# A change to a kernel

A Trainium2 kernel in Tile. Each change is traced through the code before it is run; then its result is given, and at the end why.

## The inputs

From the reference program:

~~~python
kernel_name = 'mk_decoder_postln_d1_seqx_r8_9e42a9'
~~~

The reference program's inputs, by name, type and shape:

~~~text
x: float32 [8, 128, 512]
ctx_4096: float32 [8, 128, 512]
L0_attn_scales_q: float32 [4, 4096]
L0_attn_scales_k: float32 [4, 1024]
L0_attn_scales_v: float32 [4, 1024]
L0_attn_scales_o: float32 [32, 512]
L0_attn_qw_q: int32 [512, 4096]
L0_attn_qw_k: int32 [512, 1024]
L0_attn_qw_v: int32 [512, 1024]
L0_attn_qw_o: int32 [4096, 512]
L0_xattn_Wq: float32 [512, 512]
L0_xattn_bq: float32 [512]
L0_xattn_Wk: float32 [512, 512]
L0_xattn_bk: float32 [512]
L0_xattn_Wv: float32 [512, 512]
L0_xattn_bv: float32 [512]
L0_ffn_weight: float32 [512, 512]
L0_ffn_lora_A: float32 [8, 512, 16]
L0_ffn_lora_B: float32 [8, 16, 512]
L0_ffn_gw1: float32 [32, 512]
L0_ffn_gb1: float32 [32]
L0_ffn_ln_gamma: float32 [32]
L0_ffn_ln_beta: float32 [32]
L0_ffn_gw2: float32 [8, 32]
L0_ffn_gb2: float32 [8]
~~~

## The kernel

This version passes the check below. Parts that the changes do not touch are left out, as marked.

~~~python
import math
from contextlib import ExitStack
import concourse.bass as bass
import concourse.tile as tile
from concourse import mybir
from concourse.bass import ts
from concourse.masks import make_causal_mask, make_identity
from concourse._compat import with_exitstack
F32 = mybir.dt.float32
F32R = mybir.dt.float32r
BF16 = mybir.dt.bfloat16
I32 = mybir.dt.int32
AF = mybir.ActivationFunctionType
ALU = mybir.AluOpType
AX = mybir.AxisListType
PSUM = bass.MemoryType.PSUM
P = 128
B, S, D = 8, 128, 512
N = B * S
KT = D // P
NH, NKV, HD = 32, 8, 128
REP = NH // NKV
COLS = (REP + 2) * HD
ZERO = 8.0
XH, XD = 16, 32
NE, R, TOPK = 8, 16, 2
GH = 4 * NE
FW = D + NE * R + GH
CAPACITY = int(3.0 * N / NE)
ALPHA = 1.0 / R
EPS = 1e-5
NEG = -1e30
HALF = 4
HN = HALF * S
LOAD = 10
OTHERS = {mybir.EngineType.DVE, mybir.EngineType.Activation, mybir.EngineType.Pool}
ORDERED = OTHERS | {mybir.EngineType.PE}
LEAD = 2
PROBS_AT = (24, 28)
AHEAD = 12
O_AT = (11, 13, 23, 25)
W_AT = (16, 17, 18, 23)
X_AT = (14, 15, 16, 17)
RAMP = 11
XL_ON = 'gvgv'
VALUES_FIRST = 12
VALUES_AT = (3, 3, 3, 3, 3, 3, 2)
SCORE_BANKS = ('sc', 'tr', 'av', 'po', 'proj', 'proj')
EARLY_AT = 8
POPS = 2
LATE_GROUPS = (4, 4)
SUM_ORDER = (0, 1, 2)
DIRECT = (6,)
FACTORS_AT = (1, 2)
WEIGH0_ON = 'vvgg'
WEIGH1_ON = 'vvgg'
LADD_AT = 4
GSUM_ON = 'g'
AV_SEQ = 'LAHXfNEJBWWhhGffKkfkMPWW'
GATES = ((0, 4, 'av'), (4, 2, 'sc'), (6, 1, 'po'), (7, 1, 'tr'))
GATE_IN = 5
LATE_SOFT = 6
EVACUATE = (5, 6, 7)
EVACUATE_ON = 'a'
LAST = (4, 5, 3, 0, 1, 2, 6, 7)
AGAIN = ((0, 'po'), (1, 'av'), (2, 'tr'))
END_SEQ = 'XefNPgfoTEfhGfOTfcfhusCwppsUfUFFwpDUfFDrFDrFDrFDFDFDD'
SOFT_ON = 'v'
LOW_TURNS = ((0, 4, 'tr'), (4, 4, 'av'))
SPREADS = ((4, 2, 'v'), (0, 4, 'g'), (6, 2, 'g'))
WEIGHT_TURNS = ((0, 2, 'po'), (2, 4, 'av'), (6, 2, 'tr'))
APPLY_ON = 'ppppppav'
WEIGH_ON = 'vvgg'
FIRST_WEIGHED = (2, 0, 3, 1)
SEQUENCE = 'TppApOVpOpOp'
WINDOW = (8, 7, 6, 3)
D_PL = 2
D_CL = 3
D_EXP = 3
D_NORM = 6
D_COS = 4
D_SIN = 10
D_Q = 10
D_ACC = 0
D_STAT = 3
D_POW = 3
D_APPLY = 8
D_W = 6
D_OH = 3
D_OL = 6
D_VT = 6
S_PL = 3
S_CL = 5
S_EXP = 3
S_NORM = 7
S_COS = 3
S_SIN = 10
S_Q = 10
S_ACC = 0
S_W = 6
S_OH = 3
S_OL = 8
S_VT = 6
S_LOAD = 11
STARTING = 1
DELAYS = {
    "pl": (S_PL, D_PL),
    "cl": (S_CL, D_CL),
    "exp": (S_EXP, D_EXP),
    "norm": (S_NORM, D_NORM),
    "cos": (S_COS, D_COS),
    "sin": (S_SIN, D_SIN),
    "q": (S_Q, D_Q),
    "acc": (S_ACC, D_ACC),
    "w": (S_W, D_W),
    "oh": (S_OH, D_OH),
    "ol": (S_OL, D_OL),
    "vt": (S_VT, D_VT),
    "load": (S_LOAD, LOAD),
}
FC = 'vvvvvvvvvv'
FQ = 'vgggvggggv'
FS = 'gvvvvvvvvv'
FO = 'gggg'
W0_ON = 'ggvgvgv'
W0_AT = (1, 2, 3, 6, 7)
XL0_ON = 'vvvg'
FIRST_ON = {"cos": FC, "q": FQ, "sin": FS, "ol": FO}
THEN_ON = {"cos": "v", "q": "g", "sin": "g", "ol": "g"}
BANKS = {"proj": 4, "sc": 1, "tr": 1, "av": 1, "po": 1}
def f32(ap):
    return ap.bitcast(F32)
@with_exitstack
def decoder_kernel(ctx: ExitStack, tc: tile.TileContext, a: dict, out: bass.AP):
    nc = tc.nc
    const = ctx.enter_context(tc.tile_pool(name="const", bufs=1))
    stat = ctx.enter_context(tc.tile_pool(name="stat", bufs=4))
    banks = ctx.enter_context(tc.tile_pool(name="banks", bufs=1, space=PSUM))
    def bank(tag, name, shape=(P, 512)):
        return banks.tile(
            list(shape), F32, tag=tag, name=name, bufs=BANKS[tag]
        )
    def pool(name, side="left", bufs=1):
        cm = tc.tile_pool(name=name, bufs=bufs, side=side)
        return cm, cm.__enter__()
    def close(cm):
        cm.__exit__(None, None, None)
    ident = const.tile([P, P], F32, name="ident")
    make_identity(nc, ident)
    acc = const.tile([P, B, D], F32, name="acc")
    first = stat.tile([P, 1], F32, tag="first", name="first", bufs=1)
    causal = const.tile([P, P], BF16, name="causal")
    tables = const.tile([P, 4, S], F32, name="tables")
    cos_t = {m: tables[:, i, :] for i, m in enumerate("kq")}
    sin_t = {m: tables[:, 2 + i, :] for i, m in enumerate("kq")}
    scales = const.tile([P, NKV, REP + 2, KT], F32, name="scales")
    minus_half = const.tile([P, 1], F32, name="minus_half")
    nc.gpsimd.memset(minus_half[:], -0.5)
    row0 = acc[0:1].rearrange("p b d -> p (b d)")
    one_row = row0[:, KT * COLS : KT * COLS + P]
    nc.gpsimd.memset(one_row, 1.0)
    nc.scalar.activation(first[:], minus_half[:], AF.Exp)
    def split(hi, lo, src, lo_engine=None):
        nc.scalar.copy(hi, src)
        (lo_engine or nc.vector).tensor_tensor(lo, src, f32(hi), ALU.subtract)
    def split2(hi, lo, src, n=1):
        nc.scalar.copy(hi, src)
        later(n, lambda: nc.vector.tensor_tensor(lo, src, f32(hi), ALU.subtract))
    def statistics(x, name, wait=0, aggregations=None):
        st = stat.tile([P, 6], F32, tag="bn", name=f"bn_{name}")
        nc.vector.bn_stats(st[:], x)
        mv = stat.tile([P, 2], F32, tag="mv", name=f"mv_{name}")
        rstd = stat.tile([P, 1], F32, tag="rstd", name=f"rstd_{name}")
        def aggregate():
            nc.vector.bn_aggr(mv[:], st[:])
            nc.vector.tensor_scalar(rstd[:], mv[:, 1:2], EPS, None, ALU.add)
        def power():
            nc.gpsimd.tensor_tensor(rstd[:], rstd[:], minus_half[:], ALU.pow)
        if aggregations is None:
            aggregate()
        else:
            aggregations.append(aggregate)
        if aggregations is None:
            later(wait, power)
        else:
            aggregations.append(power)
        return mv, rstd
    def normalised(x, name):
        st = stat.tile([P, 6], F32, tag="bn", name=f"bn_{name}")
        nc.vector.bn_stats(st[:], x)
        mv = stat.tile([P, 2], F32, tag="mv", name=f"mv_{name}")
        nc.vector.bn_aggr(mv[:], st[:])
        rstd = stat.tile([P, 1], F32, tag="rstd", name=f"rstd_{name}")
        nc.vector.tensor_scalar(rstd[:], mv[:, 1:2], EPS, None, ALU.add)
        nc.gpsimd.tensor_tensor(rstd[:], rstd[:], minus_half[:], ALU.pow)
        nmr = stat.tile([P, 1], F32, tag="nmr", name=f"nmr_{name}")
        nc.gpsimd.tensor_scalar(nmr[:], mv[:, 0:1], rstd[:], -1.0, ALU.mult, ALU.mult)
        return lambda: nc.scalar.activation(x, x, AF.Identity, scale=rstd[:], bias=nmr[:])
    def layernorm(dst, t, tag, wait=0):
        mv, rstd = statistics(acc[:, t, :], f"{tag}{t}", wait)
        return lambda: nc.vector.tensor_scalar(dst, acc[:, t, :], mv[:, 0:1], rstd[:], ALU.subtract, ALU.mult)
    delayed, slot, starting, instance = [], [0], [True], {}
    def later(n, f, projects=False):
        if slot[0] == 0 or n == 0:
            return f()
        delayed.append((slot[0] + n, f, projects))
    def delay(name):
        return DELAYS[name][0 if starting[0] else 1]
    def engine(name):
        n = instance[name] = instance.get(name, -1) + 1
        first = FIRST_ON[name]
        return nc.vector if (first[n] if n < len(first) else THEN_ON[name]) == "v" else nc.gpsimd
    def tick():
        slot[0] += 1
        due = sorted((d for d in delayed if d[0] <= slot[0]), key=lambda d: d[0])
        delayed[:] = [d for d in delayed if d[0] > slot[0]]
        for d in due:
            d[1]()
    def flush(of=(False, True)):
        while any(d[2] in of for d in delayed):
            d = min((d for d in delayed if d[2] in of), key=lambda d: d[0])
            delayed.remove(d)
            d[1]()
    att_cm, att = pool("att")
    proj_cm, proj = pool("proj", "right")
    xp_cm, xp = pool("xp", "right")
    xh = xp.tile([P, KT, N], F32R, name="xh")
    xl = xp.tile([P, KT, N], F32R, name="xl")
    def load_qkv(g, w, kt):
        raw = proj.tile([P, COLS], I32, tag="raw", name=f"raw{g}_{kt}", bufs=3)
        nc.sync.dma_start(raw[:], a["qkv"][g, kt])
        for i in range(2):
            c = ts(i, COLS // 2)
            later(delay("load") + delay("w") * i, lambda c=c: nc.scalar.activation(w[:, kt, c], raw[:, c], AF.Copy, bias=-ZERO), True)
    def load_o(g, woh, wol, i):
        raw = proj.tile([P, D], I32, tag="oraw", name=f"oraw{g}_{i}", bufs=2)
        sc = proj.tile([P, D], F32, tag="osc", name=f"osc{g}_{i}", bufs=2)
        nc.sync.dma_start(raw[:], a["qw_o"][ts(g * REP + i, P), :])
        nc.sync.dma_start(sc[:], a["scales_o"][g * REP + i, :].partition_broadcast(P))
        w = proj.tile([P, D], F32, tag="ow", name=f"ow{g}_{i}", bufs=2)
        hi, lo = woh[:, i, :], wol[:, i, :]
        later(delay("load"), lambda: nc.vector.scalar_tensor_tensor(w[:], raw[:], ZERO, sc[:], ALU.subtract, ALU.mult), True)
        later(delay("load") + delay("oh"), lambda: nc.scalar.copy(hi, w[:]), True)
        later(delay("load") + delay("ol"), lambda: engine("ol").tensor_tensor(lo, w[:], f32(hi), ALU.subtract), True)
    def projection(g, hf, w, j, dst, then=None):
        n = f"{g}_{hf}_{j}"
        parts = []
        def whole(kt):
            if kt == 0:
                parts.append(bank("proj", f"ps{n}"))
            for i, (y, x) in enumerate(((w[:, kt, ts(j, HD)], xh), (w0_low(j)[:, kt, :], xh), (w[:, kt, ts(j, HD)], xl))):
                nc.tensor.matmul(
                    parts[0][:], y, x[:, kt, ts(hf, HN)], start=(kt == 0 and i == 0), stop=(kt == KT - 1 and i == 2)
                )
            if kt == KT - 1:
                nc.scalar.copy(dst, parts[0][:])
                if then:
                    then()
        if g == 0:
            return [lambda kt=kt: whole(kt) for kt in range(KT)]
        def group(kt):
            ps = bank("proj", f"ps{n}_{kt}")
            for i, x in enumerate((xh, xl)):
                nc.tensor.matmul(
                    ps[:], w[:, kt, ts(j, HD)], x[:, kt, ts(hf, HN)], start=(i == 0), stop=(i == 1)
                )
            sc = scales[:, g, j, kt : kt + 1]
            if kt == 0:
                p = proj.tile([P, HN], F32, tag="part", name=f"part{n}", bufs=4)
                nc.scalar.activation(p[:], ps[:], AF.Copy, scale=sc)
                parts.append(p)
            else:
                to = dst if kt == KT - 1 else parts[0][:]
                nc.vector.scalar_tensor_tensor(to, ps[:], sc, parts[0][:], ALU.mult, ALU.add)
            if kt == KT - 1 and then:
                then()
        return [lambda kt=kt: group(kt) for kt in range(KT)]
    def table(x):
        return x.unsqueeze(1).to_broadcast([P, HALF, S])
    def seqs(x):
        return x.rearrange("p (b s) -> p b s", b=HALF)
    def roped(g, hf, w, j, dst, m):
        n = f"{g}_{hf}_{j}"
        h = HD // 2
        x = proj.tile([P, HN], F32, tag="x", name=f"x{n}", bufs=3)
        def rope():
            sw = proj.tile([P, HN], F32, tag="sw", name=f"sw{n}", bufs=3)
            nc.sync.dma_start(sw[0:h], x[h:P])
            nc.sync.dma_start(sw[h:P], x[0:h])
            t = proj.tile([P, HN], F32, tag="t", name=f"t{n}", bufs=2)
            later(delay("cos"), lambda: engine("cos").tensor_tensor(seqs(t[:]), seqs(x[:]), table(cos_t[m]), ALU.mult), True)
            later(delay("sin"), lambda: engine("sin").tensor_tensor(seqs(sw[:]), seqs(sw[:]), table(sin_t[m]), ALU.mult), True)
            later(delay("q"), lambda: engine("q").tensor_tensor(dst, t[:], sw[:], ALU.add), True)
        return projection(g, hf, w, j, x[:], rope)
    def values(g, hf, w, vh, vl):
        n = f"{g}_{hf}"
        x = proj.tile([P, HN], F32, tag="x", name=f"xv{n}", bufs=3)
        def turn():
            tr = bank("tr", f"trv{n}", (P, HALF, HD))
            for t in range(HALF):
                nc.tensor.transpose(tr[:, t, :], x[:, ts(t, S)], ident[:])
            split2(vh[:], vl[:], tr[:])
        return projection(g, hf, w, REP + 1, x[:], lambda: later(delay("vt"), turn, True))
    def projections(g, hf, w, wo):
        n = f"{g}_{hf}"
        q = att.tile([P, REP, HN], F32, tag="q", name=f"q{n}", bufs=2)
        k = att.tile([P, HN], F32, tag="k", name=f"k{n}", bufs=2)
        vh = att.tile([P, HALF, HD], F32R, tag="vh", name=f"vh{n}", bufs=2)
        vl = att.tile([P, HALF, HD], F32R, tag="vl", name=f"vl{n}", bufs=2)
        units = roped(g, hf, w, REP, k[:], "k")
        for r in (REP - 1, *range(REP - 1)):
            units += roped(g, hf, w, r, q[:, r, :], "q")
        units += values(g, hf, w, vh, vl)
        return {"q": q, "k": k, "vh": vh, "vl": vl, "wo": wo}, units
    def attention_probs(g, b, t):
# ... lines 316 to 319 left out
        nmx = stat.tile([P, REP], F32, tag="nmx", name=f"nmx{n}")
        p = att.tile([P, REP, S], F32, tag="p", name=f"p{n}", bufs=LEAD + 1)
        for r in range(REP):
            nc.vector.tensor_tensor_reduce(
                out=p[:, r, :], in0=sc[:, r, :], in1=causal[:], scale=-1.0, scalar=3e38,
                op0=ALU.add, op1=ALU.min, accum_out=nmx[:, r : r + 1],
            )
        den = stat.tile([P, REP], F32, tag="den", name=f"den{n}")
        rden = stat.tile([P, REP], F32, tag="rden", name=f"rden{n}")
        def exponentials():
            for r in range(REP):
                nc.scalar.activation(
                    p[:, r, :], p[:, r, :], AF.Exp, scale=-1.0, bias=nmx[:, r : r + 1],
                    accum_out=den[:, r : r + 1],
                )
        def normalise():
            nc.vector.reciprocal(rden[:], den[:])
            nc.gpsimd.tensor_tensor(p[:], p[:], rden[:].unsqueeze(2).to_broadcast([P, REP, S]), ALU.mult)
        later(delay("exp"), exponentials)
        later(delay("norm"), normalise)
        return p
    def attention_turn(g, b, p):
        n = f"{g}_{b}"
        tr = bank("tr", f"tr{n}", (P, REP, S))
        for r in range(REP):
            nc.tensor.transpose(tr[:, r, :], p[:, r, :], ident[:])
        ph = att.tile([P, REP, S], F32R, tag="ph", name=f"ph{n}", bufs=2)
        pl = att.tile([P, REP, S], F32R, tag="pl", name=f"pl{n}", bufs=2)
        split2(ph[:], pl[:], tr[:], delay("pl"))
        return ph, pl
    def attention_values(g, b, t, ph, pl):
        j, n = b % HALF, f"{g}_{b}"
        av = bank("av", f"av{n}", (P, REP, S))
        terms = ((t["vh"], ph), (t["vl"], ph), (t["vh"], pl))
        for i, (v, pt) in enumerate(terms):
            nc.tensor.matmul(av[:], v[:, j, :], pt[:], start=(i == 0), stop=(i == 2))
        ch = att.tile([P, REP, S], F32R, tag="ch", name=f"ch{n}", bufs=2)
        cl = att.tile([P, REP, S], F32R, tag="cl", name=f"cl{n}", bufs=2)
        split2(ch[:], cl[:], av[:], delay("cl"))
        return ch, cl
    def attention_out(g, b, t, ch, cl):
        woh, wol = t["wo"]
        po = []
        def part(i, c, w):
# ... lines 364 to 369 left out
            if i == 2:
                later(delay("acc"), lambda: nc.vector.tensor_tensor(acc[:, b, :], acc[:, b, :], po[0][:], ALU.add))
                if g == NKV - 1:
                    n = delay("acc") + D_STAT
                    def normalise():
                        later(D_APPLY, layernorm(acc[:, b, :], b, "a", D_POW))
                    later(n, normalise)
        return [lambda i=i, c=c, w=w: part(i, c, w) for i, (c, w) in enumerate(((ch, woh), (ch, wol), (cl, woh)))]
    def new_qkv(g):
        return proj.tile([P, KT, COLS], F32R, tag="w", name=f"w{g}", bufs=2)
    def new_o(g):
        return tuple(att.tile([P, REP, D], F32R, tag=f"wo{m}", name=f"wo{m}{g}", bufs=2) for m in "hl")
    w, wo = new_qkv(0), new_o(0)
    wraw = proj.tile([P, KT, COLS], I32, tag="w", name="wraw", bufs=2)
    xraw = [
        att.tile([P, KT, HN], F32, tag=tag, name=f"xraw{hf}", bufs=2) for hf, tag in enumerate(("q", "woh"))
# ... lines 386 to 388 left out
    def load_x(hf, k):
        nc.sync.dma_start(xraw[hf][:, ts(k, 2), :], xview[:, ts(k, 2), ts(hf, HN)])
    def split_x(hf, kt):
        split(xh[:, kt, ts(hf, HN)], xl[:, kt, ts(hf, HN)], xraw[hf][:, kt, :], nc.gpsimd if (XL0_ON, XL_ON)[hf][kt] == "g" else None)
    w0_q = att.tile([P, REP, D], F32R, tag="wol", name="w0_q", bufs=2)
    w0_kv = proj.tile([P, KT, 2 * HD], F32R, name="w0_kv")
    def w0_low(j):
        return w0_q[:, :, ts(j, HD)] if j < REP else w0_kv[:, :, ts(j - REP, HD)]
    PIECES = [(slice(2 * i, 2 * i + 2), REP - 1, 2) for i in range(2)]
# ... lines 398 to 402 left out
    def load_w0(n):
        kts, j, m = PIECES[n]
        c = slice(j * HD, (j + m) * HD)
        nc.sync.dma_start(wraw[:, kts, c], wview[0][:, kts, c])
    def piece(x, n):
        return x.rearrange("p (k c) -> p k c", c=PIECES[n][2] * HD)
    def spread(n, tag):
        ps = bank(tag, f"spread{n}")[:, : sizes[n]]
        nc.tensor.matmul(ps, one_row, spread_w0[:1, starts[n] : starts[n + 1]], start=True, stop=True)
        return piece(ps, n)
    def load_spread(n0, n1):
        c = slice(starts[n0], starts[n1])
        nc.sync.dma_start(spread_w0[:, c], a["scales_first"][0, c].partition_broadcast(P))
    def scale_w0(n, scs):
        kts, j, m = PIECES[n]
        c = slice(j * HD, (j + m) * HD)
        x = piece(proj.tile([P, HN], F32, tag="part", name=f"scaled{n}", bufs=4)[:, : sizes[n]], n)
        nc.vector.scalar_tensor_tensor(x, wraw[:, kts, c], ZERO, scs, ALU.subtract, ALU.mult)
        nc.scalar.copy(w[:, kts, c], x)
        e = nc.vector if W0_ON[n] == "v" else nc.gpsimd
        if j + m <= REP:
            e.tensor_tensor(w0_q[:, kts, c], x, f32(w[:, kts, c]), ALU.subtract)
# ... lines 425 to 436 left out
    causal32 = proj.tile([P, P], F32, tag="x", name="causal32", bufs=3)
    make_causal_mask(nc, causal32, NEG)
    nc.vector.tensor_copy(causal[:], causal32[:])
    gw2 = const.tile([GH + 1, NE], F32, name="gw2")
    xb = {m: const.tile([P, KT], F32, name=f"xb{m}") for m in "kq"}
    rows = {"gb1": const.tile([P, GH], F32, name="row_gb1")}
    columns = {m: const.tile([GH, 1], F32, name=f"column_{m}") for m in ("gamma", "beta")}
    def load_small():
        nc.sync.dma_start(gw2[:], a["gw2T"])
        for m in "kq":
            nc.sync.dma_start(xb[m][:], a[f"b{m}T"])
        for m in columns:
            nc.sync.dma_start(columns[m][:], a[m])
        nc.sync.dma_start(rows["gb1"][:], a["gb1"].partition_broadcast(P))
    late, values_late = [], []
    xk = {"w": {}}
    def stage(m, tag):
        raw = xk["raw" + m] = att.tile([P, KT, D], F32, tag=tag, name=f"xwraw{m}", bufs=2)
        nc.sync.dma_start(raw[:], a[f"W{m}T"].rearrange("(k p) n -> p k n", p=P))
    def weights(m, work, n):
        w = xk["w"][m] = {p: work.tile([P, KT, D], F32R, tag=f"xw{m}{p}", name=f"xw{m}{p}") for p in "hl"}
        for kt in range(KT):
            c = w["h"][:, kt, :], w["l"][:, kt, :], xk["raw" + m][:, kt, :], nc.gpsimd
            later(n + 4 * kt, lambda c=c: split(*c))
    def open_keys():
        close(xp_cm)
        xk["wcm"], work = pool("xwk")
        weights("k", work, 2)
        raw = xk["ctx0"] = att.tile([P, KT, HN], F32, tag="q", name="ctxraw0", bufs=2)
        nc.sync.dma_start(raw[:], a["ctxT"].rearrange("(k p) n -> p k n", p=P)[:, :, ts(0, HN)])
    def open_cross():
        close(proj_cm)
        xk["kvcm"], kv = pool("xkv", "right")
        xk["kT"] = [kv.tile([P, KT, HN], F32, tag=f"kT{hf}", name=f"xkT{hf}") for hf in range(1)]
        raw = xk["ctx1"] = kv.tile([P, KT, HN], F32, tag="kT1", name="ctxraw1")
        nc.sync.dma_start(raw[:], a["ctxT"].rearrange("(k p) n -> p k n", p=P)[:, :, ts(1, HN)])
        bv_raw = att.tile([P, HN], F32, tag="k", name="bv_raw", bufs=2)[:2, :]
        nc.sync.dma_start(bv_raw, a["bv"].partition_broadcast(2))
        bias = kv.tile([2, D], F32R, name="bv_rows")
        both = kv.tile([2, P], F32R, name="both_rows")
        xk["cm"], work = pool("xwork", "right")
        c = xk["c"] = {
            m: [work.tile([P, HALF, KT, S], F32R, tag=f"c{m}{hf}", name=f"ctx{m}{hf}") for hf in range(2)] for m in "hl"
        }
        w = xk["w"]
        def bias_rows():
            nc.scalar.activation(both[:], ident[:2, :], AF.Copy, bias=1.0, scale=0.0)
            nc.scalar.copy(bias[:], bv_raw)
            nc.vector.tensor_tensor(bv_raw, bv_raw, f32(bias[:]), ALU.subtract)
            nc.vector.tensor_scalar(bias[:], f32(bias[:]), ident[:2, 0:1], None, ALU.mult)
            nc.vector.scalar_tensor_tensor(bias[:], bv_raw, ident[:2, 1:2], f32(bias[:]), ALU.mult, ALU.add)
        def context(hf, n):
            for kt in range(KT):
                x = (
                    c["h"][hf][:, :, kt, :],
                    c["l"][hf][:, :, kt, :],
                    seqs(xk[f"ctx{hf}"][:, kt, :]),
                    nc.gpsimd if kt % 2 else nc.vector,
                )
                later(n + 3 * kt, lambda x=x: split(*x))
        def keys(hf, o):
            half_c = {m: x[hf].rearrange("p b k s -> p k b s") for m, x in c.items()}
            def dst():
                if len(xk["kT"]) == hf:
                    xk["kT"].append(kv.tile([P, KT, HN], F32, tag=f"kT{hf}", name=f"xkT{hf}"))
                return xk["kT"][hf][:, o, :]
            return x_projection(dst, "k", w["k"], half_c, hf, o)
# ... lines 504 to 506 left out
            def part(kt):
                if kt == 0:
                    bk.append(bank("proj", f"pxv{t}"))
                for i, (x, y) in enumerate((("h", "h"), ("h", "l"), ("l", "h"))):
                    nc.tensor.matmul(
                        bk[0][:], c[x][hf][:, j, kt, :], w["v"][y][:, kt, :], start=(kt == 0 and i == 0), stop=False
                    )
                if kt == KT - 1:
                    nc.tensor.matmul(bk[0][:], both[:], bias[:], start=False, stop=True)
                    nc.scalar.copy(values_of(t), bk[0][:])
# ... lines 517 to 527 left out
    def values_of(t):
        hf, j = divmod(t, HALF)
        if len(xk["v"]) == hf:
            pl, tag = ((xk["kv"], "v"), (xk["work"], "ch0"))[hf]
            xk["v"].append(pl.tile([P, HALF, D], F32, tag=tag, name=f"xv{hf}"))
        return xk["v"][hf][:, j, :]
# ... lines 534 to 551 left out
    def half(h):
        g, hf = divmod(h, 2)
        if g not in o_w:
            o_w[g] = new_o(g)
        return projections(g, hf, qkv_w[g], o_w[g])
    ctx.enter_context(tc.manual_schedule(engines=ORDERED))
    slot[0] = 1
# ... lines 559 to 597 left out
    def at(s):
        g, b = divmod(s, B)
        return g, b, halves[s // HALF]
    for s in range(steps):
# ... lines 602 to 621 left out
        if s == steps - 5:
            flush((True,))
            open_cross()
        if not units and s >= steps - 4:
            now, late = late[:8], late[8:]
        else:
# ... lines 628 to 634 left out
        if b in (1, 2, 5, 7) and g + 1 < NKV:
            if g + 1 not in o_w:
                o_w[g + 1] = new_o(g + 1)
            load_o(g + 1, *o_w[g + 1], (1, 2, 5, 7).index(b))
        slots = SEQUENCE.count("p")
# ... lines 640 to 666 left out
    x1 = [
        {m: p.tile([P, KT, HN], F32R, tag=f"x1{m}", name=f"x1{m}{hf}") for m in "hl"}
        for hf, p in enumerate((e2, xq))
    ]
    qT = xq.tile([P, KT, N], F32, name="xqT")
    wq = {m: xq.tile([P, KT, D], F32R, name=f"xwq{m}") for m in "hl"}
    def load_wq(kt):
        raw = xr.tile([P, D], F32, tag="raw", name=f"xwraw{kt}", bufs=2)
        nc.sync.dma_start(raw[:], a["WqT"][ts(kt, P), :])
        return lambda: split(wq["h"][:, kt, :], wq["l"][:, kt, :], raw[:], nc.gpsimd)
    turn_n = [0]
    def other_bank(name, shape=(P, 512)):
        turn_n[0] += 1
        return bank(("sc", "tr", "av", "po")[turn_n[0] % 4], name, shape)
    def transposed(tr, t):
        for kt in range(KT):
            nc.tensor.transpose(tr[:, kt, :], acc[:, t, ts(kt, P)], ident[:])
        return tr
# ... lines 685 to 694 left out
        tr = transposed(other_bank(f"tr_x1{t}", (P, KT, S)), t)
# ... lines 696 to 700 left out
    def chunk(hf, m, rg):
        return (hf * KT + m) * 4 + rg
    def scores_of(c):
        k = c // 4
        if k not in quads:
            memory = {4: (e2, "x1h"), 5: (e2, "x1l"), 6: (xk["work"], "cl0"), 7: (xk["work"], "cl1")}
            if k in memory:
                pl, tag = memory[k]
                quads[k] = pl.tile([P, 4, HALF, S], F32, tag=tag, name=f"E{k}")
            else:
                quads[k] = ep.tile([P, 4, HALF, S], F32, tag=f"E{k}", name=f"E{k}")
        return quads[k][:, c % 4]
    xscale = 1.0 / math.sqrt(XD)
    LATE = len(LATE_GROUPS)
    EARLY = (2 * XH - sum(LATE_GROUPS)) // 4
    GROUPS = EARLY + LATE
    SIZES = (4,) * EARLY + LATE_GROUPS
    FIRST = [sum(SIZES[:i]) for i in range(GROUPS + 1)]
    gmax = ep.tile([P, EARLY, S], F32, name="gmax")
    gsum = ep.tile([P, EARLY, S], F32, name="gsum")
    lmax = ep.tile([P, 1 + LATE, S], F32, name="lmax")
    mx = ep.tile([P, S], F32, name="xmx")
    tops, lsum, sums, added, order, at_end = {}, [], {}, {}, list(SUM_ORDER), []
    def group_of(c):
        return next(i for i in range(GROUPS) if c < FIRST[i + 1])
    def max_of(gi):
        return gmax[:, gi, :] if gi < EARLY else lmax[:, gi - EARLY + 1, :]
    def late_sum(k, terms, n):
        sums.setdefault(k, (n, []))[1].extend(terms)
    def add_up():
        while order and order[0] in sums:
            k = order[0]
            n, terms = sums[k]
            if not lsum:
                lsum.append(bank("proj", "lsum", (P, 1 + LATE, S)))
            for x in terms:
# ... lines 737 to 742 left out
    def across(x, n=HALF):
        return x.unsqueeze(1).to_broadcast([P, n, S])
    def by_token(x):
        return x.rearrange("p m s -> p s m")
# ... lines 747 to 761 left out
    def cross_scores(hf, m, rg):
        c = chunk(hf, m, rg)
        gi = group_of(c)
        i = c - FIRST[gi]
        if rg == 0:
            cross_products(hf, m)
        if i == 0:
            tops[gi] = xq.tile([P, HALF, S], F32, tag="top", name=f"top{gi}", bufs=1)
            nc.scalar.copy(tops[gi][:], burst[c][:])
        else:
            nc.vector.tensor_tensor(tops[gi][:], tops[gi][:], burst[c][:], ALU.max)
    def close_group(gi):
# ... lines 774 to 776 left out
        part = None if direct else ep.tile([P, HALF, S], F32, tag="part", name=f"part{gi}", bufs=1)
        e = [scores_of(c0 + i) for i in range(n)]
        def minus(i):
            nc.vector.tensor_tensor(e[i], burst.pop(c0 + i)[:], across(max_of(gi)), ALU.subtract)
        def exponential(i):
            nc.scalar.activation(e[i], e[i], AF.Exp, scale=xscale)
        def add(i):
            if direct:
                late_sum(gi - EARLY + 1, [e[i][:, j, :] for j in range(HALF)], n * HALF)
            elif i:
                (nc.gpsimd if early else nc.vector).tensor_tensor(
                    part[:], e[0] if i == 1 else part[:], e[i], ALU.add
                )
        def total():
            if early:
                nc.gpsimd.tensor_tensor(part[:, :2, :], part[:, :2, :], part[:, 2:, :], ALU.add)
                nc.gpsimd.tensor_tensor(gsum[:, gi, :], part[:, 0, :], part[:, 1, :], ALU.add)
            else:
                late_sum(gi - EARLY + 1, [part[:, j, :] for j in range(HALF)], HALF)
# ... lines 796 to 799 left out
        at = max(soft[1], soft[2])
        for i in range(n):
            if i >= 2:
                soon(at, lambda i=i: exponential(i))
            soon(at + (max(i, 1) if early else 1), lambda i=i: add(i))
        soon(at + (n - 1 if early else 1), total if not direct else lambda: None)
        if last:
            at_end.insert(
# ... lines 808 to 820 left out
    def early_factors():
        return [
            lambda: nc.vector.tensor_tensor(gmax[:], gmax[:], across(lmax[:, 0, :], EARLY), ALU.subtract),
            lambda: nc.scalar.activation(gmax[:], gmax[:], AF.Exp, scale=xscale),
            lambda: (nc.gpsimd if GSUM_ON == "g" else nc.vector).tensor_tensor(gsum[:], gsum[:], gmax[:], ALU.mult),
            lambda: late_sum(0, [gsum[:, i, :] for i in range(EARLY)], EARLY),
        ]
    soft = [{}, 0, 0]
    def soon(n, f):
        soft[0].setdefault(n, []).append(f)
    def soften():
        for f in soft[0].pop(soft[1], ()):
            f()
        soft[1] += 1
# ... lines 835 to 874 left out
    fw = xk["work"].tile([P, KT, D], F32, tag="xwvh", name="fw")
    fg = fwp.tile([P, KT, FW - D], F32, name="fg")
    lb = fwp.tile([P, D], F32, name="lb")
# ... lines 878 to 881 left out
    for kt in range(KT):
        diagonal = fw[:, kt, ts(kt, P)]
        nc.gpsimd.tensor_tensor(diagonal, diagonal, ident[:], ALU.add)
    fp = tmp = h = hT = onehot = chosen = top = pr = rank = ones = orders = weights = earlier = minus_one = f_cm = None
    def open_ffn():
        nonlocal fp, tmp, h, hT, onehot, chosen, top, pr, rank, ones, orders, weights, earlier, minus_one
        cm, fp = pool("f")
        shared = xk["work"].tile([P, 2, B, S], F32, tag="ch1", name="tmp_hT")
        tmp = shared[:, 0]
        h = fp.tile([P, B, GH], F32, name="h")
        hT = shared[: GH + 1, 1]
        onehot = fp.tile([P, TOPK, B, NE], F32, name="onehot")
        chosen = fp.tile([P, TOPK, B, NE], F32, name="chosen")
        top = fp.tile([P, TOPK, B], F32, name="top")
        pr = fp.tile([P, TOPK, B], F32, name="pr")
        rank = fp.tile([P, NE], F32, name="rank")
        ones = fp.tile([P, P], F32, name="ones")
        orders = [
            fp.tile([P, NE, 2, NE], F32, name="order"),
            fp.tile([P, TOPK, NE], F32, name="places"),
        ]
        earlier = fp.tile([P, TOPK, NE], F32, name="earlier")
        minus_one = fp.tile([P, 1], F32, name="minus_one")
        weights = fp.tile([P, TOPK, B, NE], F32, name="weights")
        return cm
    def gate_constants():
        for e in range(NE):
            nc.gpsimd.memset(rank[:, e : e + 1], float(NE - e))
        nc.gpsimd.memset(ones[:], 1.0)
        nc.gpsimd.memset(minus_one[:], -1.0)
        for k in range(TOPK):
            nc.gpsimd.memset(orders[1][:, k, :], float(k))
        of, other = (rank[:].unsqueeze(i).to_broadcast([P, NE, NE]) for i in (2, 1))
        nc.vector.tensor_tensor(orders[0][:, :, 0, :], other, of, ALU.is_lt)
        nc.vector.tensor_tensor(orders[0][:, :, 1, :], other, of, ALU.is_gt)
        nc.gpsimd.memset(hT[GH : GH + 1], 1.0)
    f_cm = open_ffn()
    gate_constants()
    total = ep.tile([P, HALF, S], F32, tag="part", name="total", bufs=1)[:, : 1 + LATE, :]
    nc.vector.tensor_tensor(total, lsum[0][:], lmax[:], ALU.mult)
    nc.vector.tensor_reduce(mx[:], by_token(total), AX.X, ALU.add)
    nc.vector.reciprocal(mx[:], mx[:])
    def early_inverse(x, y):
        nc.vector.tensor_tensor(gmax[:, x:y, :], gmax[:, x:y, :], across(mx[:], y - x), ALU.mult)
    def weigh(b, m, engine):
        hf, j = divmod(b, HALF)
        c, end = chunk(hf, m, 0), chunk(hf, m, 0) + 4
        while c < end:
            gi = group_of(c)
            n = min(end, FIRST[gi + 1]) - c
            e = quads[c // 4][:, c % 4 : c % 4 + n, j, :]
            engine.tensor_tensor(e, e, across(max_of(gi), n), ALU.mult)
            c += n
    def turn_x2(t):
        tr = transposed(bank("tr", f"tr_x2{t}", (P, KT, S)), t)
        x2f[t] = fp.tile([P, KT, S], F32, tag="x2f", name=f"x2f{t}", bufs=3)
        nc.scalar.copy(x2f[t][:], tr[:])
    def gate_in(t):
        ps = bank("av", f"pg{t}", (P, FW - D))
        for kt in range(KT):
            nc.tensor.matmul(ps[:], x2f[t][:, kt, :], fg[:, kt, :], start=(kt == 0), stop=(kt == KT - 1))
        nc.scalar.copy(tmp[:, t, :], ps[:, :P])
        ht = h[:, t, :]
        nc.vector.tensor_tensor(ht, ps[:, P:], rows["gb1"][:], ALU.add)
        return normalised(ht, f"g{t}")
    outp = {}
    def main_product(t, tag):
        def part(kt):
            if t not in outp:
                outp[t] = bank(tag, f"pf{t}")
            nc.tensor.matmul(
                outp[t][:], x2f[t][:, kt, :], fw[:, kt, :], start=(kt == 0), stop=False, skip_group_check=True
            )
        return [lambda kt=kt: part(kt) for kt in range(KT)]
    def gate_turn(t, n, tag):
        tr = bank(tag, f"trh{t}", (P, 4, S))
        for j in range(n):
            nc.tensor.transpose(tr[:GH, j, :], h[:, t + j, :], ident[:])
        nc.scalar.activation(
            hT[:GH, t : t + n, :], tr[:GH, :n, :], AF.Relu, scale=columns["gamma"][:], bias=columns["beta"][:]
        )
    def gate_out(t, n, tag):
        pg = bank(tag, f"pgate{t}", (P, n, NE))
        for j in range(n):
            nc.tensor.matmul(pg[:, j, :], hT[:, t + j, :], gw2[:], start=True, stop=True)
        return pg
    def gate_top(t, n, pg):
        first = fp.tile([P, n], F32, name=f"gfirst{t}")
        second = fp.tile([P, n, NE], F32, name=f"second{t}")
        def each(x):
            return x.unsqueeze(2).to_broadcast([P, n, NE])
        def choose(k):
# ... lines 974 to 983 left out
            if k == 0:
                nc.vector.scalar_tensor_tensor(second[:], oh, -3e38, gates, ALU.mult, ALU.add)
        def place():
            gates, before = rank_tiles[0][:, 0], rank_tiles[1]
            nc.vector.tensor_copy(gates, pg[:, 0, :])
            of, other = (gates.unsqueeze(i).to_broadcast([P, NE, NE]) for i in (2, 1))
            nc.vector.tensor_tensor(before[:, :, 0, :], other, of, ALU.is_gt)
            nc.vector.tensor_tensor(before[:, :, 1, :], other, of, ALU.is_ge)
            nc.vector.tensor_tensor(before[:], before[:], rank_tiles[2][:], ALU.mult)
            nc.vector.tensor_reduce(first[:], before[:].rearrange("p e a f -> p e (a f)"), AX.X, ALU.add)
            nc.vector.tensor_tensor(
                onehot[:, :, t, :], first[:].unsqueeze(1).to_broadcast([P, TOPK, NE]), rank_tiles[3][:], ALU.is_equal
            )
        def values():
            both = second[:]
            (nc.gpsimd if SOFT_ON == "g" else nc.vector).tensor_tensor(
                both, onehot[:, :, t, :], rank_tiles[0][:, 0].unsqueeze(1).to_broadcast([P, TOPK, NE]), ALU.mult
            )
            nc.vector.tensor_reduce(top[:, :, t], both, AX.X, ALU.add)
        if n == 1:
            first = fp.tile([P, NE], F32, name=f"place{t}")
            second = fp.tile([P, TOPK, NE], F32, name=f"both{t}")
            rank_tiles = [fp.tile([P, 1, NE], F32, name=f"gates{t}"), fp.tile([P, NE, 2, NE], F32, name=f"before{t}"), *orders]
            return [place, values]
        return [lambda: choose(0), lambda: choose(1)]
    def gate_softmax(t, n):
        p0, p1 = (pr[:, k, t : t + n] for k in range(TOPK))
        engine = nc.gpsimd if t and SOFT_ON == "g" else nc.vector
        def start():
            engine.tensor_tensor(p0, top[:, 1, t : t + n], top[:, 0, t : t + n], ALU.subtract)
            nc.scalar.activation(p1, p0, AF.Exp)
        def end():
            if t == 0:
                nc.vector.tensor_reduce(
                    earlier[:], onehot[:, :, :n, :].rearrange("p k t e -> p k e t"), AX.X, ALU.add
                )
            engine.tensor_scalar(p0, p1, 1.0, None, ALU.add)
            if engine is nc.vector:
                nc.vector.reciprocal(p0, p0)
            else:
                nc.gpsimd.tensor_tensor(p0, p0, minus_one[:].to_broadcast([P, n]), ALU.pow)
            engine.tensor_tensor(p1, p1, p0, ALU.mult)
            for k in range(TOPK):
                engine.tensor_tensor(
                    chosen[:, k, t : t + n, :],
                    onehot[:, k, t : t + n, :],
# ... lines 1030 to 1033 left out
    def engine_of(m, on=WEIGH_ON):
        return nc.vector if on[m] == "v" else nc.gpsimd
    for m in FIRST_WEIGHED:
        early_inverse(m, m + 1)
# ... lines 1038 to 1043 left out
    def cross_values(i):
        av = bank("sc", f"xav{i}", (P, KT, S))
        hf, j = divmod(i, HALF)
        for k in range(XH):
            m, g = divmod(k, 4)
            nc.tensor.matmul(
                av[ts(g, XD), m, :],
                values_of(i)[:, ts(k, XD)],
                scores_of(chunk(hf, m, g))[:, j, :],
                start=True,
                stop=True,
                tile_position=(0, g * XD),
            )
        avs[i] = fwp.tile([P, KT, S], F32, tag="raw", name=f"avs{i}", bufs=KT)
        nc.scalar.copy(avs[i][:], av[:])
    def cross_residual(i):
        tr = bank("po", f"tr_av{i}", (P, KT, S))
        for m in range(KT):
            nc.tensor.transpose(tr[:, m, :], avs[i][:, m, :], ident[:])
        res = acc[:, i, :].rearrange("p (d h) -> p d h", h=XH)
        nc.vector.tensor_tensor(
            res, res, tr[:].rearrange("p m (g d) -> p d m g", g=4).rearrange("p d m g -> p d (m g)"), ALU.add
        )
        apply[i] = normalised(acc[:, i, :], f"x{i}")
    def evacuate(t):
        if EVACUATE_ON == "a":
            nc.scalar.copy(acc[:, t, :], outp.pop(t)[:])
        else:
            nc.vector.tensor_copy(acc[:, t, :], outp.pop(t)[:])
    def gate(k, what):
        t, n, tag = GATES[k]
        if what == "G":
            gate_turn(t, n, tag)
        elif what == "H":
            pg[k] = gate_top(t, n, gate_out(t, n, tag))
        else:
            pg[k].pop(0)()
    def step(what, i, state):
        if what == "L" and i - 1 in apply:
            apply.pop(i - 1)()
        elif what == "W" and i + 2 < B:
            m = state["w"] = state.get("w", -1) + 1
            weigh(i + 2, m, engine_of(m))
        elif what == "A" and i < B:
            cross_values(i)
        elif what == "B" and i < B:
            cross_residual(i)
        elif what == "X" and i:
            turn_x2(i - 1)
        elif what == "P" and i:
            norm[i - 1] = gate_in(i - 1)
        elif what == "N" and norm:
            norm.pop(min(norm))()
        elif (what == "G" and i == GATE_IN) or (what in "Hh" and i == GATE_IN + 1):
            gate(0, what)
        elif what == "M" and i == B - 1:
            apply.pop(i)()
        elif what == "k" and i == B - 1:
            gate(1, "h")
        elif what in "JK" and i == B - 1:
            gate(1, "GH"["JK".index(what)])
        elif what == "E" and i in EVACUATE:
            evacuate(EVACUATE.index(i))
        elif what == "f" and fill:
            fill.pop(0)()
    for i in range(B):
        state = {}
        for what in AV_SEQ:
            step(what, i, state)
        while fill:
            fill.pop(0)()
        if i:
            fill.extend(main_product(i - 1, "proj"))
    shared_low = ep.tile([P, 2, B, S], F32, tag="E0", name="low")
    lows, spread_out = shared_low[:, 0], shared_low[:, 1].rearrange("p t (e r) -> p t e r", r=R)
    allowed_low = ep.tile([P, B, S], F32, tag="E1", name="allowed_low")
    allowed = fp.tile([P, TOPK, NE], F32, name="allowed")
    counts = []
    def count():
        if not counts:
            gate(3, "h")
            counts.append(bank("tr", "pcount", (P, TOPK, NE)))
            nc.tensor.matmul(counts[0][:], ones[:], earlier[:], start=True, stop=False)
            for t in range(LATE_SOFT, B - 1):
                nc.tensor.matmul(counts[0][:], ones[:], onehot[:, :, t, :], start=False, stop=False)
            return
        pc, t = counts[0], B - 1
        nc.tensor.matmul(pc[:], ones[:], onehot[:, :, t, :], start=False, stop=True)
        nc.vector.tensor_scalar(allowed[:], pc[:], float(CAPACITY), ALPHA, ALU.is_le, ALU.mult)
    def weight(t, n):
        nc.vector.tensor_tensor(
            weights[:, :, t : t + n, :],
            chosen[:, :, t : t + n, :],
            allowed[:].unsqueeze(2).to_broadcast([P, TOPK, n, NE]),
            ALU.mult,
        )
    def spread_weight(t, n, on):
        x, y = (weights[:, k, t : t + n, :].unsqueeze(3).to_broadcast([P, n, NE, R]) for k in range(TOPK))
        (nc.gpsimd if on == "g" else nc.vector).tensor_tensor(spread_out[:, t : t + n], x, y, ALU.add)
    def turn_low(n, size, tag):
        tr = bank(tag, f"trt{n}", (P, size, S))
        for i in range(size):
            nc.tensor.transpose(tr[:, i, :], tmp[:, LAST[n + i], :], ident[:])
        nc.scalar.copy(lows[:, n : n + size, :], tr[:])
    def turn_weight(n, size, tag):
        tr = bank(tag, f"trw{n}", (P, size, S))
        for i in range(size):
            nc.tensor.transpose(tr[:, i, :], shared_low[:, 1, LAST[n + i], :], ident[:])
        nc.vector.tensor_tensor(allowed_low[:, n : n + size, :], lows[:, n : n + size, :], tr[:], ALU.mult)
    def again(t, tag):
        outp[t] = bank(tag, f"pa{t}")
        nc.tensor.matmul(outp[t][:], ident[:], acc[:, t, :], start=True, stop=False, skip_group_check=True)
    def finish(n):
        t = LAST[n]
        whole = t in outp
        ps = outp[t] if whole else bank("tr", f"pl{t}")
        nc.tensor.matmul(ps[:], allowed_low[:, n, :], lb[:], start=not whole, stop=True, skip_group_check=True)
        y = ps[:]
        if not whole:
            y = acc[:, t, :]
            nc.vector.tensor_tensor(y, y, ps[:], ALU.add)
        mine = []
        mv, rstd = statistics(y, f"f{t}", aggregations=mine)
        while aggregations:
            aggregations.pop(0)()
        if n % 3 == 0:
            o = fp.tile([P, D], F32, tag="x2f", name=f"o{t}", bufs=3)
        else:
            o = fwp.tile([P, D], F32, tag="raw", name=f"o{t}", bufs=KT)
        nmr = stat.tile([P, 1], F32, tag="nmr", name=f"nmr{t}")
        if APPLY_ON[n] == "p":
            mine.append(lambda: nc.gpsimd.tensor_scalar(nmr[:], mv[:, 0:1], rstd[:], -1.0, ALU.mult, ALU.mult))
        aggregations.extend(mine)
        def apply():
            if APPLY_ON[n] == "v":
                nc.vector.tensor_scalar(o[:], y, mv[:, 0:1], rstd[:], ALU.subtract, ALU.mult)
            else:
                if APPLY_ON[n] == "a":
                    nc.vector.tensor_scalar(nmr[:], mv[:, 0:1], rstd[:], -1.0, ALU.mult, ALU.mult)
                nc.scalar.activation(o[:], y, AF.Identity, scale=rstd[:], bias=nmr[:])
            nc.sync.dma_start(out[t], o[:])
        return apply
    more = [lambda t=t, tag=tag: again(t, tag) for t, tag in AGAIN]
    early_soft, late_soft = gate_softmax(0, LATE_SOFT), gate_softmax(LATE_SOFT, B - LATE_SOFT)
    low_turns = [lambda x=x: turn_low(*x) for x in LOW_TURNS]
    weight_turns = [lambda x=x: turn_weight(*x) for x in WEIGHT_TURNS]
    spreads = [lambda x=x: spread_weight(*x) for x in SPREADS]
    to_weigh = [(0, LATE_SOFT), (LATE_SOFT, B - LATE_SOFT)]
    ends, before, aggregations = list(range(B)), [], []
    for what in END_SEQ:
        if what == "f":
            if fill:
                fill.pop(0)()
        elif what == "r":
            if more:
                more.pop(0)()
        elif what == "X":
            turn_x2(7)
            fill += main_product(7, "sc")
        elif what == "P":
            norm[7] = gate_in(7)
        elif what == "G":
            norm.pop(7)()
            gate(3, "G")
        elif what == "O":
            gate(3, "H")
        elif what in "go":
            gate(2, "GH"["go".index(what)])
        elif what == "h":
            gate(2, "h")
        elif what in "eE":
            early_soft.pop(0)()
        elif what == "N":
            norm.pop(min(norm))()
        elif what in "cC":
            count()
        elif what == "s":
            late_soft.pop(0)()
        elif what == "u":
            gate(3, "h")
        elif what == "w":
            weight(*to_weigh.pop(0))
        elif what == "p":
            spreads.pop(0)()
        elif what == "T":
            low_turns.pop(0)()
        elif what == "U":
            weight_turns.pop(0)()
        elif what in "FQ":
            while LAST[ends[0]] == 7 and fill:
                fill.pop(0)()
            if more:
                assert LAST[ends[0]] not in [t for t, _ in AGAIN] or LAST[ends[0]] in outp
            before.append(finish(ends.pop(0)))
            while what == "F" and aggregations:
                aggregations.pop(0)()
        elif what == "D":
            while len(before) == 1 and aggregations:
                aggregations.pop(0)()
            before.pop(0)()
    close(f_cm)
    close(fw_cm)
    close(e_cm)
    close(xk["cm"])
    close(xk["kvcm"])
    close(e2_cm)
def kernel(**inputs):
    import numpy as np
    import concourse.bacc as bacc
    from concourse.bass_utils import run_bass_kernel_spmd
    i = {k: np.asarray(v) for k, v in inputs.items()}
    def flatT(x):
        return x.reshape(-1, x.shape[-1]).T
    inv_freq = (1.0 / np.float32(10000.0) ** (np.arange(0, HD, 2, dtype=np.float32) / np.float32(HD))).astype(
        np.float32
    )
    freqs = inv_freq[:, None] * np.arange(S, dtype=np.float32)[None, :]
    cos, sin = np.cos(freqs), np.sin(freqs)
    cos, sin = np.concatenate([cos, cos]), np.concatenate([-sin, sin])
    scale = np.float32(1.0 / math.sqrt(HD))
    def by_head(x, heads):
        x = x.reshape(-1, P, NKV, heads * HD)
        return x.transpose(2, 0, 1, 3)
    def scales_by_head(x, heads):
        return x.reshape(KT, NKV, heads, HD).transpose(3, 1, 2, 0)
    def first_scales():
        q, k, v = (i[f"L0_attn_scales_{m}"][:, : n * HD] for m, n in (("q", REP), ("k", 1), ("v", 1)))
        early = np.concatenate([q[:, (REP - 1) * HD :], k], axis=1)
        return np.concatenate([x.reshape(-1) for x in (early, q[:, : (REP - 1) * HD], v)])[None]
    laid_out = {
        "x": i["x"],
        "xT": flatT(i["x"]),
        "ctxT": flatT(i["ctx_4096"]),
        "tables": np.stack([cos, cos * scale, sin, sin * scale], axis=1),
        "qkv": np.concatenate(
            [by_head(i[f"L0_attn_qw_{m}"], n) for m, n in (("q", REP), ("k", 1), ("v", 1))], axis=3
        ),
        "scales_first": first_scales(),
        "scales_qkv": np.concatenate(
            [scales_by_head(i[f"L0_attn_scales_{m}"], n) for m, n in (("q", REP), ("k", 1), ("v", 1))], axis=2
        ),
        "qw_o": i["L0_attn_qw_o"],
        "scales_o": i["L0_attn_scales_o"],
# ... lines 1287 to 1301 left out
        "gb1": i["L0_ffn_gb1"],
        "gamma": i["L0_ffn_ln_gamma"][:, None],
        "beta": i["L0_ffn_ln_beta"][:, None],
        "gw2T": np.concatenate([i["L0_ffn_gw2"].T, i["L0_ffn_gb2"][None]]),
    }
    nc = bacc.Bacc("TRN2", target_bir_lowering=False, num_devices=1)
    arrays, args = {}, {}
    for name, x in laid_out.items():
        x = np.ascontiguousarray(x)
        arrays[f"in_{name}"] = x
        args[name] = nc.dram_tensor(f"in_{name}", x.shape, mybir.dt.from_np(x.dtype), kind="ExternalInput").ap()
    out = nc.dram_tensor("out", (B, S, D), F32, kind="ExternalOutput").ap()
# ... lines 1314 to 1318 left out
~~~

## The check

Each version is built for the chip and then run in the instruction-level simulator with its race detector on. The run must end, and the outputs must be finite and agree with the reference within bounds. A version can fail by a data race, a semaphore race, a deadlock, NaN or inf, wrong values, a read of memory that it has not written, or a refusal by the build. The simulator fills memory that was never written with NaN and refuses most reads of bytes that still belong to an earlier tile. Tile gives a tile its slot at its first write; tiles of one tag take their slots in the order in which the code first writes them, while other ready work may be reordered; a deadlock over slots is found when the kernel is built. The race detector takes semaphore waits and drains, with what follows from them, as order. Queue order serves between TensorE's matmuls and transposes, except in the row-tile case below; on another engine it does not order a compute instruction's write after an earlier compute instruction's read, whatever the distance. It also counts as data races, when nothing orders them, two engines on one PSUM bank and 32-partition quadrant, reads included; two matmuls from different row tiles of one tiling mode into one bank and quadrant; and two Pool instructions in which different Q7 cores both read or both write the same 16 partitions, the cores being counted from each operand's start partition. A wait on an engine's compute instruction covers its earlier compute instructions. Most reads of SBUF or PSUM bytes last written under another tensor's name are refused, padding included.

## Change 1, to the kernel above

~~~diff
--- before.py
+++ after.py
@@ -64,10 +64,10 @@
 EVACUATE_ON = 'a'
 LAST = (4, 5, 3, 0, 1, 2, 6, 7)
 AGAIN = ((0, 'po'), (1, 'av'), (2, 'tr'))
-END_SEQ = 'XefNPgfoTEfhGfOTfcfhusCwppsUfUFFwpDUfFDrFDrFDrFDFDFDD'
+END_SEQ = 'XefNPgfoTEfhGfOTfchusCfwppUUsFFfwpFDrFDfUrFDrFDFDFDDD'
 SOFT_ON = 'v'
 LOW_TURNS = ((0, 4, 'tr'), (4, 4, 'av'))
-SPREADS = ((4, 2, 'v'), (0, 4, 'g'), (6, 2, 'g'))
+SPREADS = ((4, 2, 'v'), (0, 4, 'v'), (6, 2, 'g'))
 WEIGHT_TURNS = ((0, 2, 'po'), (2, 4, 'av'), (6, 2, 'tr'))
 APPLY_ON = 'ppppppav'
 WEIGH_ON = 'vvgg'
@@ -166,15 +166,20 @@
     def split2(hi, lo, src, n=1):
         nc.scalar.copy(hi, src)
         later(n, lambda: nc.vector.tensor_tensor(lo, src, f32(hi), ALU.subtract))
-    def statistics(x, name, wait=0, aggregations=None):
+    def statistics(x, name, wait=0, aggregations=None, eps=None):
         st = stat.tile([P, 6], F32, tag="bn", name=f"bn_{name}")
         nc.vector.bn_stats(st[:], x)
         mv = stat.tile([P, 2], F32, tag="mv", name=f"mv_{name}")
         rstd = stat.tile([P, 1], F32, tag="rstd", name=f"rstd_{name}")
+        def epsilon(engine):
+            engine.tensor_scalar(rstd[:], mv[:, 1:2], EPS, None, ALU.add)
         def aggregate():
             nc.vector.bn_aggr(mv[:], st[:])
-            nc.vector.tensor_scalar(rstd[:], mv[:, 1:2], EPS, None, ALU.add)
+            if eps is nc.vector:
+                epsilon(nc.vector)
         def power():
+            if eps is not nc.vector:
+                epsilon(nc.gpsimd)
             nc.gpsimd.tensor_tensor(rstd[:], rstd[:], minus_half[:], ALU.pow)
         if aggregations is None:
             aggregate()
@@ -1163,7 +1168,7 @@
             y = acc[:, t, :]
             nc.vector.tensor_tensor(y, y, ps[:], ALU.add)
         mine = []
-        mv, rstd = statistics(y, f"f{t}", aggregations=mine)
+        mv, rstd = statistics(y, f"f{t}", aggregations=mine, eps=nc.vector if n >= B - 2 else None)
         while aggregations:
             aggregations.pop(0)()
         if n % 3 == 0:
~~~

### Trace

1. The hunks in order.
 - `END_SEQ` is reordered. It touches the issue order of `fill`, `count`, softmax, weights, `turn_weight`, `again` and `finish`/`apply`, with PSUM tags `po`, `av`, `tr`, `sc`, `proj`.
 - `SPREADS[1]` moves `spread_out[:, 0:4]` from Pool to Vector.
 - `statistics` gains `eps`. The addition to `rstd` runs inside `aggregate` on Vector, or inside `power` on Pool.
 - `finish` passes `nc.vector` for n = 6, 7 and None otherwise.

2. Letter counts of the new sequence, tail `...OTfchusCfwppUUsFFfwpFDrFDfUrFDrFDFDFDDD`. F appears 8 times and D 8 times, matching `ends` and `before`. U is 3, p is 3, w is 2, s is 2, e/E is 2, T is 2 and r is 3. Each list is popped exactly as often as it has printed entries; the return of `gate_softmax` is left out, but its number of pops is unchanged. The two h and one u give gate 2 its place and values and gate 3 its values, while the first `count()` gives gate 3 its place.

3. Does the gate chain keep its producers first? The first h places token tile 6 and `O` produces `pgate7`. Then `c` copies it through `place`, and runs counts over `earlier` and `onehot` 6. The second h writes `top` for 6, u writes it for 7, and s then reads 6 and 7. `C` multiplies `onehot` 7 and writes `allowed`. The first w reads `chosen[0:6]`, which E made, and `allowed`. The second s now follows two spreads and two turns, yet it precedes the second w, the only printed reader of `chosen[6:8]` after it. Some lines of `end` are left out; the regions shown for it stay those of t = 6, 7.

4. Does each weight turn read spread data? SPREADS writes 4..5, then 0..3, both before the first U. U number 1 transposes LAST[0..1] = 4, 5. U number 2 transposes 3, 0, 1, 2. The third p writes 6..7 before U number 3, which transposes 6, 7. All bytes of `shared_low[:, 1]` are written under that tile. `lows` is filled by both T steps earlier.

5. Does `finish` outrun the weight turns? n = 0, 1 need `allowed_low[:, 0:2]`, from U1. n = 2..5 need U2. The order is F0 F1, then F2 D0, r, F3 D1, f U3, r, F4 D2, r, F5 D3, F6 D4, F7 D5 D6 D7. U3 comes after F3 and before F6, so n = 6, 7 have their data.

6. `AGAIN` and PSUM slots. r1 puts t = 0 in `po`, whose previous tile `trw0` was read by U1's multiply. F3 has t = 0, so `outp` holds it. r2 puts t = 1 in `av` after U2's multiply, before F4. r3 puts t = 2 in `tr` after U3's multiply, before F5. Before that, `tr` held `pcount`, whose last reader is `C`, ahead of U3. Had r3 preceded U3, U3 would have needed the bank before its reader could be issued; the sequence does not do that. The assertion in F holds for t = 0, 1, 2.

7. Main products. At the end loop `fill` has four parts for t = 6; X adds four for t = 7. f1 to f4 finish t = 6 and f5 opens `sc`. f6 is after C, f7 after F1 and f8 before U3. F7 is the t = 7 finish, so its four parts precede `stop=True`. No other tile opens a group in `sc` in between, so the accumulation bits stay as they were: by the Trainium skill's PSUM page, a start flag clears a whole bank per quadrant, and `again` starts only in `po`, `av` and `tr`. The t = 3..6 results occupy the four `proj` slots.

8. Up to three `finish` results now await `apply`, against two before. Do the rings of four stand it? At F4, `mv`, `rstd` and `nmr` for n = 0 are reused; D0 was issued after F2. At F5 n = 1 is reused, with D1 issued after F3. At F6 n = 2 is reused, with D2 issued after F4. At F7 n = 3 is reused, with D3 issued after F5. Every old reader is earlier in the fixed engine order, so no cycle forms.

9. Output tiles are first written in D. n = 0, 3, 6 use `x2f` with three slots; the last three holders are x2f 5, 6, 7. D0 can have x2f 5's slot, whose products and gate input are finished. D3 comes after f4, so x2f 6 is done, and D6 comes after f8, so x2f 7 is done. The five others rotate through four `raw` slots; D7 waits only for the DMA of n = 1, already issued.

10. The moved epsilon. For n < 6, `power` runs `epsilon(nc.gpsimd)` immediately before pow. Who writes `rstd` before pow reads it? The Pool `tensor_scalar` over the same [P,1] column, from `mv[:, 1:2]` that `bn_aggr` wrote in `aggregate`, which is popped first. Both operands are in SBUF, so the Pool's lack of a PSUM port is not met. The Trainium skill's GPSIMD page warns about a Pool instruction reading partitions another core wrote; here each core keeps its own 16 partitions, and Tile adds the dependency wait for the shared tile.

11. `layernorm` calls take eps=None too. There `aggregate` is immediate, `later(3, power)` follows, and the apply is due at 8. So `rstd` is first written at +3 and read at +8. Its tag order follows the order of the power calls, with a later first write only shortening its hold. `mv` was already held until apply, so the new Pool read at +3 lengthens nothing.

12. n = 6, 7: `eps is nc.vector` puts the addition in `aggregate`. Could the identity test miss? Then both tests would take the Pool branch, still exactly one addition. With a match, `aggregate` adds and `power` does not. EPS is never added twice or omitted.

13. Vector spread of 0..3: output [P, 4, 8, 16] from two broadcasts of `weights`, all SBUF and F32. This is the form the first entry already has on Vector with n = 2. Its write and the later PE transposes are cross-engine dependencies on one tile, for which Tile places waits.

14. Weighing. No printed step leaves an unordered access, unwritten operand or slot cycle. The riskiest new access is the reuse of `rstd`/`mv` with three finishes pending; it is closed by `before.pop(0)()` for n-4 being issued ahead of each F for n. The next is U3 against r3 on `tr`, closed by their order in the string. The forecast is a pass, with left-out softmax lines the small residual doubt.

Verdict before the run: it passes the check (chance of passing: 90 in 100).

### Result

The version passed the check. It also gave the right result on a Trainium2 chip.

## Why change 1 passed

A near version deadlocked:

~~~text
DeadlockException: Deadlock detected!
Tile trw6_7952 (needed by I-7953, InstMatmult from kernel.py::1156) is waiting for a slot of tag 'tr' of pool 'banks' (bufs=1); all of that tag's slots are held by pa2_7950.
If the tiles on a line above must be live at the same time, raise bufs= for their tag or give some of them another tag.
  line 1319, in kernel: with tile.TileContext(nc) as tc:
~~~

From that version to this one:

~~~diff
--- before.py
+++ after.py
@@ -65,5 +65,5 @@
 LAST = (4, 5, 3, 0, 1, 2, 6, 7)
 AGAIN = ((0, 'po'), (1, 'av'), (2, 'tr'))
-END_SEQ = 'XefNPgfoTEfhGfOTfchusCfwppUUsFFfwpFDrFDfrFDrUFDFDFDDD'
+END_SEQ = 'XefNPgfoTEfhGfOTfchusCfwppUUsFFfwpFDrFDfUrFDrFDFDFDDD'
 SOFT_ON = 'v'
 LOW_TURNS = ((0, 4, 'tr'), (4, 4, 'av'))
~~~

The easiest place to break was bank tag `tr`, which `BANKS` gives one slot. Two late tiles want it: `trw6`, from the last entry of `WEIGHT_TURNS`, `(6, 2, 'tr')`, and `pa2`, from `AGAIN`, `(2, 'tr')`. The readers of `pa2` come from `finish(5)`, whose token tile is `LAST[5]` = 2: `bn_stats` is issued at the sixth F, and the last one, the `activation` in `apply` that reads `y`, at the sixth D.

`END_SEQ` in this version ends `FDfUrFDrFDFDFDDD`. The third U is issued before the second r, so `turn_weight` writes and reads `trw6` before the third r puts `pa2` in the slot.

The near version had `FDfrFDrUFDFDFDDD`. There the third r took `tr` for `pa2`, then U asked for `trw6` while the sixth F and the sixth D still stood behind it in the fixed order. The message says exactly this: `trw6` waits for a slot of tag `tr`, "held by pa2". The rule comes from the message and the stated slot rule: with one slot, a tile's last reader must not stand behind the next tile's first write, or behind work that needs that next tile, in the fixed order.

The longer backlog also holds. At most three finishes are pending, `stat` has four slots for each of `mv`, `rstd` and `nmr`, and before each F from the fifth on the D for the finish four places back has been issued.

The trace in hindsight. The forecast was right. Step 6 decided it: it put r3 after U3's multiply and said that the opposite order would leave U3 needing the bank too early, which is what the near version's message shows. Recounted: eight F, eight D, three U, three r, eight f; at most three pending finishes against two before; output slots as step 9 gives them. Steps 2 and 3 rested partly on left-out lines of `gate_softmax` and `end`; the pass settles that doubt, and the chip run gave the right result too. Step 14 ranked the `rstd`/`mv` reuse above the `tr` order; no run shows the ring of four failing, whereas the `tr` order is the one shown to fail.

To carry over. When a string or list reorders issue in a manually scheduled kernel, walk each one-slot tag through the new order and check that every holder's last reader is issued before the next tile's first write. Then count the results pending against the slots of their tags.
